# A change to a kernel

A Trainium2 kernel in raw Bass. Each change is traced through the code before it is run; then its result is given, and at the end why.

## The kernel

This version passes the check below. Parts that the changes do not touch are left out, as marked.

~~~python
from contextlib import ExitStack
from functools import partial
import numpy as np
import concourse.bass as bass
from concourse import mybir
ALU = mybir.AluOpType
ACT = mybir.ActivationFunctionType
AX_X = mybir.AxisListType.X
F32 = mybir.dt.float32
F32R = mybir.dt.float32r
I32 = mybir.dt.int32
P = 128
# ... lines 13 to 15 left out
QUARTERS = 4
RAW_SLOTS = 8
Q, K, V, O, G, F = range(6)
def adaln_attention_ffn(nc, x, ids_expert, ids_lora, w_cond, w_qkv, q_w, q_b, k_w, k_b, w_out,
                        w_base, b_base, lora_a, lora_b, w_ffn, b_ffn, ffn_a, ffn_b, gate_w, gate_b, out):
    B, S, D = x.shape
    E = w_cond.shape[0]
    KC = D // P
    NT = B * S // P
    PAIRS = NT // 2
    HEADS = 32
    DH = D // HEADS
    QO = D // QUARTERS
    OB = QO // P
    RANK = lora_a.shape[1]
    N_LORA = lora_a.shape[0]
    MAXR = ffn_a.shape[0]
    NG = gate_w.shape[0]
    AG = MAXR + NG
    R2 = 2 * RANK
    FCH = (D + AG) // 3
# ... lines 37 to 42 stand in the diff
    SCALE = float(DH) ** -0.5
    SLOPES = [float(np.float32(1.0) / np.float32(2.0) ** np.float32((h + 1) * 8.0 / HEADS)) for h in range(HEADS)]
    x_rows = x.rearrange("b s d -> (b s) d").rearrange("(t p) d -> t p d", p=P)
    out_rows = out.rearrange("b s d -> (b s) d").rearrange("(t p) d -> t p d", p=P)
    wc_rows = w_cond.rearrange("e (q ob p) i -> q ob e p i", q=QUARTERS, p=P)
    w_rows = {Q: w_qkv[0:D, :], K: w_qkv[D:2 * D, :], V: w_qkv[2 * D:3 * D, :], O: w_out, G: w_ffn}
    base_cols = w_base.rearrange("(k p) (i n) -> i p k n", p=P, n=P)
    lora_b_rows = lora_b.rearrange("n (o p) r -> n p o r", p=P)
    ffn_b_rows = ffn_b.rearrange("(o p) r -> p o r", p=P)
    def dram(name, chunked):
        return nc.dram_tensor(name, (NT, P, KC, P) if chunked else (NT, P, D), F32).ap()
    xT_d = dram("xT_d", True)
    cT_d = dram("cT_d", True)
    tr_d = {Q: dram("qT_d", True), K: dram("kT_d", True), V: dram("attT_d", True),
            O: dram("x1T_d", True)}
    g_d = nc.dram_tensor("g_d", (NT, R2, 2, FW), F32).ap()
    b_d = nc.dram_tensor("b_d", (FW,), F32).ap()
    act_src = {Q: cT_d, K: cT_d, V: cT_d, O: tr_d[V], F: tr_d[O]}
    with ExitStack() as ctx:
        def sb(name, shape, dt=F32, scope=ctx):
            return scope.enter_context(nc.sbuf_tensor(name, shape, dt))
# ... lines 64 to 67 left out
        ident = sb("ident", [P, P])
        ids_sb = sb("ids_sb", [1, 2 * B], I32)
# ... lines 70 to 75 left out
        seq_mask = sb("seq_mask", [R2, P])
# ... lines 77 to 86 left out
        cT_sb = sb("cT_sb", [P, 2, OB, P], F32, cond)
# ... lines 88 to 95 left out
        la_T = sb("la_T", [P, KC, R2])
        u_seq = sb("u_seq", [R2, P])
        u_st = sb("u_st", [P, P], F32R)
# ... lines 99 to 106 left out
        w_hi = {Q: w0_hi, K: w1_hi, V: w0_hi, O: w1_hi, G: wg_hi, F: w1_hi}
        w_lo = {Q: w0_lo, K: w1_lo, V: w0_lo, O: w1_lo, G: wg_lo, F: w1_lo}
        act_raw = sb("act_raw", [P, 2, KC, P])
# ... lines 110 to 113 left out
        aux = sb("aux", [P, 2, D], F32, until_o)
        tr_sb = sb("tr_sb", [P, 2, KC, P], F32, until_o)
        until_o.close()
        g_out = sb("g_out", [P, 2, FW], F32R)
        bias_row = sb("bias_row", [P, FW])
        over_tr = sb("over_tr", [P, 4 * D - 3 * FW])
# ... lines 120 to 122 left out
        rel = sb("rel", [P, S], F32, attn)
        smax = sb("smax", [P, HEADS], F32, attn)
        ssum = sb("ssum", [P, HEADS], F32, attn)
        attn.close()
        combine = ExitStack()
        bb_row = sb("bb_row", [P, D], F32, combine)
        ident_r = sb("ident_r", [P, P], F32R, combine)
        bias_col = sb("bias_col", [P, KC + 1], F32, combine)
        bias_add = sb("bias_add", [P, KC + 1], F32, combine)
        bias_part = sb("bias_part", [P, KC], F32, combine)
        combine.close()
        gl_st = sb("gl_st", [P, 2, FW], F32R)
        la_raw = sb("la_raw", [R2, D])
        q_in, k_in = (aux[:, n, :].rearrange("p (k n) -> p k n", k=KC) for n in range(2))
        v_nat = tr_sb[:, 0, :, :].rearrange("p k n -> p (k n)")
# ... lines 138 to 144 left out
        xps = [bank(f"xps{n}") for n in range(4)]
        acc3 = [acc[0], acc[1], wps[0]]
# ... lines 147 to 153 left out
        xT_loaded, xs_hi_ready, xs_lo_ready, c_low_ready, c_summed, c_ready, cpair_done, c_turned, cT_ready, cT_stored = (
# ... lines 155 to 158 left out
        act_loaded, act_hi_ready, act_lo_ready = (sem2(n) for n in ("act_loaded", "act_hi_ready", "act_lo_ready"))
        acc_done = [sem2(f"acc_done{c}_") for c in range(3)]
        acc_free = [sem(f"acc_free{c}") for c in range(3)]
        stats_step, var_ready, std_ready = (sem(n) for n in ("stats_step", "var_ready", "std_ready"))
        nat_ready, turned, tr_ready, tr_stored = (sem2(n) for n in ("nat_ready", "turned", "tr_ready", "tr_stored"))
# ... lines 164 to 169 left out
        mask_ready, bb_in, wb_loaded, bias_cleared, bias_add_in, bias_step, bias_col_ready, bias_stored, bias_row_in = (
# ... lines 171 to 173 left out
        ident_r_ready, comb_hi, g_stored = (sem(n) for n in ("ident_r_ready", "comb_hi", "g_stored"))
        la_turned, la_ready = (sem(n) for n in ("la_turned", "la_ready"))
        u_done, u_masked, u_step, u_ready = (sem(n) for n in ("u_done", "u_masked", "u_step", "u_ready"))
        fb_turned, fb_hi_ready, fb_lo_ready = (sem(n) for n in ("fb_turned", "fb_hi_ready", "fb_lo_ready"))
# ... lines 178 to 186 left out
        def over_tiles(eng, main, tail):
            def pair(j):
                main(2 * j + 1, j, 1)
                tail(2 * j, j, 0)
                main(2 * j + 2, j + 1, 0)
                tail(2 * j + 1, j, 1)
            main(0, 0, 0)
            with eng.Fori(0, PAIRS - 2) as j:
                pair(j)
            pair(PAIRS - 2)
            main(NT - 1, PAIRS - 1, 1)
            tail(NT - 2, PAIRS - 1, 0)
        def over_quarters(blocks, tiles, last_tail):
            for q in range(QUARTERS):
                blocks(q, 0)
                if q > 0:
                    last_tail(q - 1)
                blocks(q, 1)
                tiles(q)
            last_tail(QUARTERS - 1)
# ... lines 207 to 239 left out
        def over_last(eng, main, tail):
            def pair(j):
                main(2 * j + 1, j, 1)
                tail(2 * j, j, 0)
                main(2 * j + 2, j + 1, 0)
                tail(2 * j + 1, j, 1)
            main(0, 0, 0)
# ... lines 247 to 249 left out
            main(NT - 1, PAIRS - 1, 1)
            tail(NT - 2, PAIRS - 1, 0)
            tail(NT - 1, PAIRS - 1, 1)
        def uses(p, i):
# ... lines 254 to 263 stand in the diff
            return xps[2:4] if p == Q and b % 2 else wps
        def nothing(*_):
            pass
        def loads(p, b):
            if p < O:
                return KC * (p - 1) + b + 1
            return KC * (p - 1) + 4 * (b + 1) if p == O else KC * (p + 2) + b + 1
        block = ctx.enter_context(nc.Block())
        @block.sync
        def _(sp):
            start(sp, from_one_sp)
            sp.dma_start(ids_sb[0:1, 0:B], ids_expert.rearrange("(a n) -> a n", a=1)).then_inc(ids_in, 16)
            sp.dma_start(ids_sb[0:1, B:2 * B], ids_lora.rearrange("(a n) -> a n", a=1)).then_inc(ids_in, 16)
# ... lines 277 to 279 left out
            def load_block(q, m, s):
                if q == QUARTERS:
                    sp.dma_start(wc_raw[:, s, :], w_rows[Q][s * P:(s + 1) * P, :]).then_inc(wc_loaded[s], 16)
                else:
                    sp.dma_start(wc_raw[:, s, :], wc_rows[q, s % OB, (RAW_SLOTS * m + s) // OB, :, :]).then_inc(wc_loaded[s], 16)
# ... lines 285 to 288 left out
            def load_x(t, u):
                sp.dma_start(x_in[:, u, :, :].rearrange("p k n -> p (k n)"),
                             x_rows[bass.ds(t, 1), :, :].rearrange("a p d -> p (a d)")).then_inc(x_loaded[u], 16)
            def load_xT(q, t, i, u):
                sp.wait_ge(xs_lo_ready[u], PAIRS * q + i)
# ... lines 294 to 303 stand in the diff
                    if q == 0:
                        if not last:
# ... lines 306 to 309 left out
                        sp.dma_start(xT_d[bass.ds(t, 1), :, :, :].rearrange("a p k n -> p (a k n)"),
                                     x_tr[:, u, :, :].rearrange("p k n -> p (k n)")).then_inc(xT_stored[u], 16)
                    elif not last:
# ... lines 313 to 326 stand in the diff
                        sp.wait_ge(wc_turned[banks(s)[1]], turns(q, 0, s) + 1)
                        load_block(q, 1, s)
            def load_w(p, b):
                if not (p == K and isinstance(b, int) and b == 0):
                    sp.wait_ge(w_turned[1], blocks(p, b))
                if isinstance(b, int) and b == KC:
                    sp.dma_start(w_raw[0:MAXR, :], ffn_a).then_inc(w_loaded, 16)
                    sp.dma_start(w_raw[MAXR:AG, :], gate_w).then_inc(w_loaded, 16)
                elif p == O:
                    for g in range(4):
                        src = w_out.rearrange("n (c g d) -> n g c d", g=4, d=DH)[bass.ds(b * P, P), g, :, :]
                        sp.dma_start(w_raw[:, g * KC * DH:(g + 1) * KC * DH].rearrange("p (c d) -> p c d", d=DH), src).then_inc(w_loaded, 16)
                else:
                    sp.dma_start(w_raw[:, :], w_rows[p][bass.ds(b * P, P), :]).then_inc(w_loaded, 16)
            def load_act(p, t, i, u):
                sp.wait_ge(act_lo_ready[u], uses(p, i))
                if p == F and not (isinstance(t, int) and t < 2):
                    sp.wait_ge(u_done, t - 1)
# ... lines 345 to 361 stand in the diff
                sp.dma_start(act_raw[:, u, :, :].rearrange("p k n -> p (k n)"),
                             act_src[p][bass.ds(t, 1), :, :, :].rearrange("a p k n -> p (a k n)")).then_inc(act_loaded[u], 16)
            def load_lora(t, i, u):
                adapters = [sp.value_load(ids_sb[0:1, bass.ds(B + 2 * t + s, 1)], min_val=0, max_val=N_LORA - 1) for s in range(2)]
                if not (isinstance(t, int) and t == 0):
                    sp.wait_ge(la_turned, t)
# ... lines 368 to 374 stand in the diff
                                 g_d[bass.ds(t, 1), :, n % 2, :].rearrange("a r n -> (a r) n")).then_inc(gl_loaded[u], 16)
            def load_base_block(b):
                sp.wait_ge(w_turned[1], blocks(G, KC) + 1)
                if b:
                    sp.wait_ge(bias_step, 3 * b - 2)
                if b == KC:
                    sp.dma_start(w_raw[0:MAXR, :], ffn_a).then_inc(wb_loaded, 16)
# ... lines 382 to 392 stand in the diff
                sp.dma_start(bias_row[:, :], b_d.partition_broadcast(P)).then_inc(bias_row_in, 16)
                for w in range(2):
                    sp.dma_start(ffn_b_nat[:, :, w * MAXR:(w + 1) * MAXR], ffn_b_rows).then_inc(fb_loaded[w], 16)
            def load_qk(t, i, u):
                if not (isinstance(t, int) and t == 0):
                    sp.wait_ge(scores_done, 4 * t)
                sp.wait_ge(tr_stored[u], 16 * (uses(K, i) + 1) + 1)
                for n, (src, loaded) in enumerate(((tr_d[Q], q_loaded), (tr_d[K], k_loaded))):
                    sp.dma_start(aux[:, n, :], src[bass.ds(t, 1), :, :, :].rearrange("a p k n -> p (a k n)")).then_inc(loaded, 16)
            def main(p, t, i, u):
                if not (isinstance(t, int) and t >= NT - 2):
                    load_act(p, t + 2, i + 1, u)
                else:
                    load_act(p + 1, u, 0, u)
                if p == V:
                    if isinstance(t, int) and t == 0:
                        for w in range(2):
                            sp.wait_ge(tr_stored[w], 16 * uses(K, 0) + 1)
                    load_qk(t, i, u)
                if p == O:
                    if isinstance(t, int) and t == 0:
                        sp.wait_ge(scores_done, 4 * NT)
                    sp.wait_ge(acc_free[1], NT * O + t)
                    sp.dma_start(aux[:, u, :], x_rows[bass.ds(t, 1), :, :].rearrange("a p d -> p (a d)")).then_inc(res_loaded[u], 16)
            def main_combine(t, i, u):
                if t + 2 < GT:
                    load_act(G, t + 2, i + 1, u)
                else:
                    load_act(F, u, 0, u)
                if t == 0:
                    for w in range(2):
                        sp.wait_ge(turned[w], uses(V, PAIRS) + 1)
                    sp.dma_start(bb_row[:, :], b_base.partition_broadcast(P)).then_inc(bb_in, 16)
                    sp.wait_ge(bias_cleared, 2)
                    with nc.allow_non_contiguous_dma(reason="biases by column"):
                        sp.dma_start(bias_add[:, 0:KC], b_ffn.rearrange("(k p) -> p k", p=P)).then_inc(bias_add_in, 16)
                        sp.dma_start(bias_add[MAXR:AG, KC:KC + 1], gate_b.rearrange("(p k) -> p k", k=1)).then_inc(bias_add_in, 16)
# ... lines 430 to 442 stand in the diff
                    load_act(F, t + 2, i + 1, u)
                if not (isinstance(t, int) and t == NT - 1):
                    load_lora(t + 1, i + u, 1 - u)
            def prep(p, b):
                if not (isinstance(b, int) and b >= KC - 1):
                    load_w(p + 1, b + 1)
                elif p == O:
                    if b == KC - 1:
                        load_w(G, KC)
                else:
                    load_w(p + 2, 0)
            def tail(p, t, i, u):
                sp.wait_ge(tr_ready[u], uses(p, i) + 2)
                sp.dma_start(tr_d[p][bass.ds(t, 1), :, :, :].rearrange("a p k n -> p (a k n)"),
                               tr_sb[:, 1 if p == V else u, :, :].rearrange("p k n -> p (k n)")).then_inc(tr_stored[u], 16)
            def tail_last(t, i, u):
                sp.wait_ge(acc_free[2], GT + t + 2)
                sp.dma_start(out_rows[bass.ds(t, 1), :, :].rearrange("a p d -> p (a d)"), nat[:, u, :]).then_inc(out_stored[u], 16)
            for s in range(RAW_SLOTS):
# ... lines 462 to 477 stand in the diff
                sp.wait_ge(tr_stored[u], 16 * PAIRS * 4 + 1)
                sp.wait_ge(xT_stored[u], 16 * PAIRS)
        @block.tensor
        def _(pe):
# ... lines 482 to 502 left out
            def turn_c(q, t, j, u):
                pe.wait_ge(c_ready[u], PAIRS * q + j + 1)
                pe.wait_ge(cT_ready[u], PAIRS * q + j + 1)
# ... lines 506 to 508 left out
            def tiles(q):
                def main(t, j, u):
                    if q == 0 and not (isinstance(t, int) and t == NT - 1):
                        turn_x(t + 1, j + u, 1 - u)
                    for s in range(2):
# ... lines 514 to 524 left out
                        last.then_inc(cpair_done[u] if s else cfirst_done, 1)
# ... lines 526 to 531 left out
            for w in range(2):
                pe.wait_ge(cT_ready[w], QUARTERS * PAIRS + 1)
            def turn_w(p, b):
                rows = AG if isinstance(b, int) and b == KC else P
                extra = 16 if rows == AG else 0
                if p == Q:
                    pe.wait_ge(wc_loaded[b], 16 * (2 * QUARTERS + 1))
                else:
                    pe.wait_ge(w_loaded, 16 * loads(p, b) + extra)
                raw = wc_raw[:, b, :] if p == Q else w_raw[0:rows, :]
                for h in range(2):
                    if p != Q:
# ... lines 544 to 546 left out
                    for k in range(4):
                        last = nc.tensor.transpose(w_banks(p, b)[h][:, k * P:k * P + rows],
                                                   raw[:, (4 * h + k) * P:(4 * h + k + 1) * P], ident[0:rows, 0:rows])
                    last.then_inc(w_turned[h], 1)
            def lora_a_in(t):
# ... lines 552 to 573 stand in the diff
                for r in range(2):
# ... lines 575 to 584 stand in the diff
                    return
                half, chunks = step // 4, (2 * (step % 4), 2 * (step % 4) + 1)
                if step == 0:
                    pe.wait_ge(q_loaded, 16 * t + 16)
                    pe.wait_ge(k_loaded, 16 * t + 16)
                    if isinstance(t, int) and t == 0:
                        for w in range(2):
                            pe.wait_ge(tr_ready[w], uses(V, 0) + 1)
                    else:
                        pe.wait_ge(scores_biased, 4 * t + 1)
                if step == 4 and not (isinstance(t, int) and t == 0):
                    pe.wait_ge(tr_ready[1 - u], uses(V, i + u) + 1)
# ... lines 597 to 626 left out
            def main(p, t, i, u):
                pe.wait_ge(act_hi_ready[u], uses(p, i) + 1)
                pe.wait_ge(act_lo_ready[u], uses(p, i) + 1)
                for c in range(2):
                    pe.wait_ge(acc_free[c], NT * p + t + 1)
                    between = nothing
                    if p == V and not (isinstance(t, int) and t == 0):
                        between = partial((score, turn_early)[c], t - 1, i + u - 1, 1 - u)
                    if p == O and isinstance(t, int) and t == 0:
                        between = partial((score, turn_early)[c], NT - 1, PAIRS - 1, 1)
                    products(p, u, c, acc[c][:, :], slice(c * 512, (c + 1) * 512), True, between).then_inc(acc_done[c][u], 1)
            def main_combine(t, i, u):
                pe.wait_ge(act_hi_ready[u], uses(G, i) + 1)
# ... lines 640 to 655 stand in the diff
                for c in range(3):
                    pe.wait_ge(acc_free[c], (tiles_before(F) if c < 2 else GT) + t + 1)
                    products(F, u, c, acc3[c][:, 0:FCH], slice(c * FCH, (c + 1) * FCH), True)
                    if c == 0:
                        pe.wait_ge(u_ready, t + 1)
                        pe.wait_ge(gl_loaded[u], 64 * (i + 1))
                        if not (isinstance(t, int) and t == NT - 1):
                            lora_a_in(t + 1)
                    last = nc.tensor.matmul(acc3[c][:, 0:FCH], u_st[:, :], gl_st[:, u, c * FCH:(c + 1) * FCH],
                                            start=False, stop=True, skip_group_check=True)
                    if c == 0:
                        last.then_inc(ag_done, 1)
                        if not (isinstance(t, int) and t == NT - 1):
                            turn_a(t + 1)
# ... lines 670 to 685 stand in the diff
                if p == V:
                    pe.wait_ge(v_spread, t + 1)
                    pe.wait_ge(tr_ready[1 - u], uses(V, i + u) + 1)
                    def weigh_v(g):
                        pe.wait_ge(pT_ready[g % 2], 2 * t + g // 2 + 2)
                        for n in range(4):
                            hp = 4 * g + n
                            for s in range(2):
                                col = hp // 2 % 4 * P + s * S
                                last = nc.tensor.matmul(xps[2 + hp // 8][S * (hp % 2):S * (hp % 2) + S, col:col + S],
# ... lines 696 to 708 left out
                pe.wait_ge(tr_ready[u], uses(p, i) + 1)
# ... lines 710 to 712 left out
            for b in range(KC):
                turn_w(Q, b)
            over_phases(pe, before, main, prep, tail, nothing)
            before(G)
            over_combine(pe, main_combine, tail)
            before_last()
            over_last(pe, main_last, nothing)
        @block.scalar
        def _(act):
            start(act, from_one_act)
            act.wait_ge(consts_ready, 1)
            def copy_c(q, t, j, u):
# ... lines 725 to 730 stand in the diff
                        act.wait_ge(cpair_done[w], PAIRS * q)
                for s in range(RAW_SLOTS):
                    for h, b in enumerate(banks(s)):
                        act.wait_ge(wc_turned[b], turns(q, m, s) + 1)
                        nc.scalar.activation(wc[:, 4 * m + s // OB, 4 * h:4 * h + 4, 0, s % OB * P:(s % OB + 1) * P],
                                             xps[b][:, :].rearrange("p (k n) -> p k n", k=4), ACT.Copy).then_inc(wc_hi_ready[b], 1)
            def tiles(q):
                def copy_x(t, i, u):
# ... lines 739 to 742 left out
                    nc.scalar.activation(x_tr[:, u, 0:4, :].rearrange("p k n -> p (k n)"), xps[2][:, :], ACT.Copy).then_inc(x_copied_a, 1)
                def split_hi(q, t, i, u):
# ... lines 745 to 750 left out
                    if not (q == 0 and isinstance(t, int) and t < 2):
                        act.wait_ge(cpair_done[u], PAIRS * q + i)
                    nc.scalar.activation(x_st[:, u, :, :, 0, :], x_tr[:, u, :, :].rearrange("p k (s n) -> p k s n", s=2),
                                         ACT.Copy).then_inc(xs_hi_ready[u], 1)
                def main(t, j, u):
                    if not (isinstance(t, int) and t == NT - 1):
                        split_hi(q, t + 1, j + u, 1 - u)
                    elif q < QUARTERS - 1:
                        split_hi(q + 1, 0, 0, 0)
                    for s in range(2):
                        if s:
                            act.wait_ge(cpair_done[u], PAIRS * q + j + 1)
                        else:
                            act.wait_ge(cfirst_done, NT * q + t + 1)
                        if not (q == 0 and isinstance(t, int) and t == 0):
                            act.wait_ge(c_summed[s], NT * q + t)
# ... lines 767 to 773 stand in the diff
                if p == Q and b == 0:
                    for w in range(2):
                        act.wait_ge(cpair_done[w], PAIRS * QUARTERS)
                if isinstance(b, int) and b == 0 and p >= 1:
                    for w in range(2):
                        act.wait_ge(acc_done[1][w], uses(p - 1, 0))
                for h in range(2):
                    act.wait_ge(w_turned[h], blocks(p, b) + 1)
                    cols = slice(0, AG) if last_block else bass.ds(off + b * P, P)
# ... lines 783 to 789 stand in the diff
            def copy_a(t):
# ... lines 791 to 797 stand in the diff
                    act.wait_ge(pT_used[g % 2], (2 * t if g % 2 == 0 else t) + 2)
                elif g == 0:
# ... lines 800 to 802 left out
                nc.scalar.activation(pT_sb[:, g % 2, :, :].rearrange("p a n -> p (a n)"), xps[g % 2][:, :], ACT.Copy).then_inc(pT_ready[g % 2], 1)
            def exponentials(t):
                for g in range(4):
                    act.wait_ge(shifted, 4 * t + g + 1)
                    part = scores[:, 8 * g:8 * g + 8, :]
                    nc.scalar.activation(part, part, ACT.Exp).then_inc(exp_ready, 1)
            def main(p, t, i, u):
# ... lines 810 to 821 left out
                if p in (Q, K):
                    act.wait_ge(var_ready, NT * p + t + 1)
                    nc.scalar.activation(std_rstd[:, 0:1], mean_var[:, 1:2], ACT.Sqrt, bias=eps_col[:, 0:1]).then_inc(std_ready, 1)
            def main_combine(t, i, u):
                if t + 1 < GT:
                    split_act(G, t + 1, i + u, 1 - u)
                else:
                    split_act(F, 0, 0, 0)
# ... lines 830 to 847 stand in the diff
                    copy_a(t + 1)
                act.wait_ge(gate_step, 6 * t + 2)
                nc.scalar.activation(gate[:, 2, :], gate[:, 1, :], ACT.Exp).then_inc(gate_exp, 1)
                act.wait_ge(aT_done, t + 1)
                act.wait_ge(acc_free[2], GT + t + 1)
                nc.scalar.activation(aT_st[:, :], wps[1][:, 0:P], ACT.Copy).then_inc(aT_ready, 1)
            def prep(p, b):
                split_w(p + 1, b)
            def tail(p, t, i, u):
# ... lines 857 to 860 left out
                if p == V:
                    act.wait_ge(tr_stored[1 - u], 16 * uses(p, i + u) + 1)
                else:
                    act.wait_ge(tr_stored[u], 16 * uses(p, i) + 1)
# ... lines 865 to 872 left out
                last.then_inc(tr_ready[u], 1)
            def mid(p, t, i, u):
# ... lines 875 to 883 left out
                for s in range(2):
                    pairs = v_bd[:, s, :, :].rearrange("p (g m) d -> p g m d", g=4)
                    for two in range(2):
                        last = nc.scalar.activation(pairs[two * S:(two + 1) * S, :, :, two * DH:(two + 1) * DH],
# ... lines 888 to 894 stand in the diff
            for b in range(KC):
                split_w(Q, b)
            over_phases(act, nothing, main, prep, tail, mid)
            over_combine(act, main_combine, tail)
            before_last()
            over_last(act, main_last, nothing)
        @block.vector
        def _(dve):
            start(dve, from_one_dve)
            dve.wait_ge(cols_in, 64)
            nc.vector.tensor_scalar(ln_cols[:, 0:2, :], ln_cols[:, 0:2, :], SCALE, None, ALU.mult).then_inc(cols_scaled, 1)
            def copy_blocks(q, m):
                for s in range(RAW_SLOTS):
                    for h, b in enumerate(banks(s)):
                        dve.wait_ge(wc_hi_ready[b], turns(q, m, s) + 1)
                        hi, lo = (wc[:, 4 * m + s // OB, 4 * h:4 * h + 4, a, s % OB * P:(s % OB + 1) * P] for a in range(2))
                        nc.vector.tensor_tensor(lo, xps[b][:, :].rearrange("p (k n) -> p k n", k=4),
                                                hi.bitcast(F32), ALU.subtract).then_inc(wc_lo_ready[b], 1)
            def tiles(q):
                def copy_x(t, i, u):
# ... lines 915 to 919 left out
                    nc.vector.tensor_copy(x_tr[:, u, 4:8, :].rearrange("p k n -> p (k n)"), xps[3][:, :]).then_inc(x_copied_v, 1)
# ... lines 921 to 927 left out
                def main(t, j, u):
# ... lines 929 to 957 left out
            def bias_max(t, g):
                n, part = 4 * t + g, scores[:, 8 * g:8 * g + 8, :]
# ... lines 960 to 963 left out
            def normalize(t, g):
                n, part = 4 * t + g, scores[:, 8 * g:8 * g + 8, :]
# ... lines 966 to 986 left out
            def main(p, t, i, u):
# ... lines 988 to 1013 left out
                if p == O:
                    dve.wait_ge(turned[u], uses(p, i) + 1)
                    if isinstance(t, int) and t == 0:
                        dve.wait_ge(turned[1], uses(O, 0) + 1)
                    dve.wait_ge(res_loaded[u], 16 * i + 16)
                    for c in range(2):
                        dve.wait_ge(acc_done[c][u], uses(p, i) + 1)
                        part = (slice(None), u, slice(c * 512, (c + 1) * 512))
                        nc.vector.tensor_tensor(nat[part], acc[c][:, :], aux[part], ALU.add).then_inc(acc_free[c], 1)
            def base_bias(b):
                n = AG if b == KC else P
                dve.wait_ge(wb_loaded, 16 * (b + 1) + (16 if b == KC else 0))
                nc.vector.tensor_tensor(nat[0:n, 0, :], w_raw[0:n, :], bb_row[0:n, :], ALU.mult).then_inc(bias_step, 1)
# ... lines 1027 to 1030 left out
            def main_combine(t, i, u):
                if t == 0:
                    for w in range(2):
                        dve.wait_ge(turned[w], uses(V, PAIRS) + 1)
                    nc.vector.tensor_copy(ident_r[:, :], ident[:, :]).then_inc(ident_r_ready, 1)
                    nc.vector.memset(bias_col[:, :], 0.0).then_inc(bias_cleared, 1)
                    nc.vector.memset(bias_add[:, :], 0.0).then_inc(bias_cleared, 1)
# ... lines 1038 to 1045 stand in the diff
                    dve.wait_ge(bias_cleared, 2)
                    for w in range(2):
                        dve.wait_ge(turned[w], uses(O, PAIRS) + 1)
                if t <= KC:
                    base_bias(t)
                if t == KC:
                    dve.wait_ge(bias_add_in, 32)
                    dve.wait_ge(bias_step, 3 * KC + 3)
                    nc.vector.tensor_tensor(bias_col[:, 0:KC], bias_col[:, 0:KC], bias_add[:, 0:KC], ALU.add).then_inc(bias_col_ready, 1)
                    nc.vector.tensor_tensor(bias_col[0:AG, KC:KC + 1], bias_col[0:AG, KC:KC + 1], bias_add[0:AG, KC:KC + 1], ALU.add).then_inc(bias_col_ready, 1)
            def before_last():
                for r in range(2):
                    dve.wait_ge(fb_hi_ready, 2)
                    nc.vector.tensor_tensor(fb_lo[:, 0, r * 512:(r + 1) * 512], xps[2 + r][:, :],
                                            fb_hi[:, 0, r * 512:(r + 1) * 512].bitcast(F32), ALU.subtract).then_inc(fb_lo_ready, 1)
                dve.wait_ge(bias_row_in, 16)
# ... lines 1062 to 1068 stand in the diff
                nc.vector.tensor_copy(u_st[0:R2, :], u_seq[:, :]).then_inc(u_step, 1)
                nc.vector.tensor_copy(u_st[R2:2 * R2, :], u_seq[:, :]).then_inc(u_step, 1)
                dve.wait_ge(u_step, 3 * t + 2)
                nc.vector.tensor_tensor(u_st[2 * R2:3 * R2, :], u_seq[:, :], u_st[0:R2, :].bitcast(F32), ALU.subtract).then_inc(u_step, 1)
# ... lines 1073 to 1086 stand in the diff
                nc.vector.tensor_tensor(ag[:, :], acc[0][:, 0:AG], bias_row[:, 0:AG], ALU.add).then_inc(ag_ready, 1)
                dve.wait_ge(ag_ready, t + 1)
                nc.vector.tensor_reduce(gate[:, 0, 0:1], ag[:, MAXR:AG], AX_X, ALU.max).then_inc(gate_step, 1)
                dve.wait_ge(gate_step, n + 1)
                nc.vector.tensor_scalar(gate[:, 1, :], ag[:, MAXR:AG], gate[:, 0, 0:1], None, ALU.subtract).then_inc(gate_step, 1)
# ... lines 1092 to 1094 left out
                nc.vector.tensor_tensor(gate[:, 4, 0:1], gate[:, 3, 0:1], gate[:, 3, 1:2], ALU.mult).then_inc(gate_step, 1)
                dve.wait_ge(gate_step, n + 4)
                nc.vector.tensor_tensor(gate[:, 5, 0:1], gate[:, 4, 0:1], gate[:, 3, 2:3], ALU.mult).then_inc(gate_step, 1)
# ... lines 1098 to 1101 left out
                nc.vector.tensor_scalar(a_msk[:, 32:64], ag[:, 32:64], gate[:, 5, 0:1], None, ALU.mult).then_inc(gate_step, 1)
# ... lines 1103 to 1117 left out
        def _(pool):
# ... lines 1119 to 1130 left out
            for q in range(QUARTERS):
                def main(t, j, u):
# ... lines 1133 to 1158 left out
            def shift(t):
                for g in range(4):
                    part = scores[:, 8 * g:8 * g + 8, :]
                    pool.wait_ge(max_ready, 4 * t + g + 1)
                    nc.gpsimd.tensor_tensor(part, part, smax[:, 8 * g:8 * g + 8].unsqueeze(2).to_broadcast([P, 8, S]), ALU.subtract).then_inc(shifted, 1)
            def main(p, t, i, u):
# ... lines 1165 to 1211 left out
~~~

## The check

Each version is built for the chip and then run in the instruction-level simulator with its race detector on. The run must end, and the outputs must be finite and agree with the reference within bounds. A version can fail by a data race, a semaphore race, a deadlock, NaN or inf, wrong values, a read of memory that it has not written, or a refusal by the build. The simulator fills memory that was never written with NaN and refuses most reads of bytes that still belong to an earlier tile. The race detector takes semaphore waits and drains, with what follows from them, as order. Queue order serves between TensorE's matmuls and transposes, except in the row-tile case below; on another engine it does not order a compute instruction's write after an earlier compute instruction's read, whatever the distance. It also counts as data races, when nothing orders them, two engines on one PSUM bank and 32-partition quadrant, reads included; two matmuls from different row tiles of one tiling mode into one bank and quadrant; and two Pool instructions in which different Q7 cores both read or both write the same 16 partitions, the cores being counted from each operand's start partition. A wait on an engine's compute instruction covers its earlier compute instructions. Most reads of SBUF or PSUM bytes last written under another tensor's name are refused, padding included.

## Change 1, to the kernel above

~~~diff
--- before.py
+++ after.py
@@ -37,6 +37,8 @@
     FW = D + AG
     LT = B * RANK // P
     GT = KC + LT
+    ADAPTER_TILES = {2 + 2 * a: a for a in range(LT)}
+    COLUMN_TILES = {t: n for n, t in enumerate(t for t in range(GT) if t not in ADAPTER_TILES)}
     assert S * 2 == P and FCH * 3 == D + AG and 4 * R2 == P and 2 * MAXR == P and NG == 4
     assert RAW_SLOTS == KC and E * OB == 2 * RAW_SLOTS and OB == 2 and E == 8
     assert D % 512 == 0 and NT % 2 == 0 and HEADS * S == 2048
@@ -254,10 +256,10 @@
             return PAIRS * min(p, G) + (GT // 2 if p == F else 0) + i
         def tiles_before(p):
             return NT * min(p, G) + (GT if p == F else 0)
-        def acts_in(p, i):
-            if p == G and i >= KC // 2:
-                return 16 * (uses(G, KC // 2) + P // RANK * (i - KC // 2 + 1))
-            return 16 * (uses(p, i) + 1 + (LT // 2 * (P // RANK - 1) if p == F else 0))
+        def acts_in(p, i, u):
+            last = GT if p == F else 2 * i + u if p == G else -1
+            adapters = sum(t % 2 == u and t <= last for t in ADAPTER_TILES)
+            return 16 * (uses(p, i) + 1 + (P // RANK - 1) * adapters)
         def blocks(p, b):
             return KC * p + b
         def w_banks(p, b):
@@ -294,10 +296,6 @@
                 sp.wait_ge(xT_stored[u], 16 * PAIRS)
                 sp.dma_start(x_tr[:, u, :, :].rearrange("p k n -> p (k n)"),
                              xT_d[bass.ds(t, 1), :, :, :].rearrange("a p k n -> p (a k n)")).then_inc(xT_loaded[u], 16)
-            def store_c(q, t, j, u):
-                sp.wait_ge(cT_ready[u], PAIRS * q + j + 2)
-                sp.dma_start(cT_d[bass.ds(t, 1), :, OB * q:OB * q + OB, :].rearrange("a p k n -> p (a k n)"),
-                             cT_sb[:, u, :, :].rearrange("p k n -> p (k n)")).then_inc(cT_stored[u], 16)
             def tiles(q):
                 def main(t, j, u):
                     last = isinstance(t, int) and t >= NT - 2
@@ -313,14 +311,15 @@
                         load_xT(q, t + 2, j + 1, u)
                     if last and q < QUARTERS - 1:
                         load_xT(q + 1, u, 0, u)
-                    if last and q == QUARTERS - 1:
-                        load_act(Q, u, 0, u)
                     if isinstance(t, int):
                         load_next(q, {0: (2, 3), NT - 3: (4, 5), NT - 2: (6,), NT - 1: (7,)}[t])
+                    if q == QUARTERS - 1 and isinstance(t, int) and t == NT - 1:
+                        for w in range(2):
+                            load_act(Q, w, 0, w)
                 load_next(q, (0, 1))
                 if q == QUARTERS - 1:
                     load_w(K, 0)
-                over_tiles(sp, main, partial(store_c, q))
+                over_tiles(sp, main, nothing)
             def reload(q, m):
                 if m == 0:
                     for s in range(RAW_SLOTS):
@@ -345,17 +344,18 @@
                 if p == Q and isinstance(t, int) and t < 2:
                     for w in range(2):
                         sp.wait_ge(xs_lo_ready[w], PAIRS * QUARTERS)
+                        sp.wait_ge(cpair_done[w], PAIRS * QUARTERS)
                     sp.wait_ge(cT_stored[u], 16 * (PAIRS * (QUARTERS - 1) + 1) + 1)
                 if p == O:
                     sp.wait_ge(tr_stored[u], 16 * (uses(V, i) + 1) + 1)
                 if p == F:
                     sp.wait_ge(tr_stored[u], 16 * (uses(O, i) + 1) + 1)
                 if p == G:
-                    if t < KC:
-                        sp.dma_start(act_raw[:, u, :, :], base_cols[t, :, :, :]).then_inc(act_loaded[u], 16)
+                    if t in COLUMN_TILES:
+                        sp.dma_start(act_raw[:, u, :, :], base_cols[COLUMN_TILES[t], :, :, :]).then_inc(act_loaded[u], 16)
                         return
                     for n in range(P // RANK):
-                        adapter = sp.value_load(ids_sb[0:1, bass.ds(B + P // RANK * (t - KC) + n, 1)], min_val=0, max_val=N_LORA - 1)
+                        adapter = sp.value_load(ids_sb[0:1, bass.ds(B + P // RANK * ADAPTER_TILES[t] + n, 1)], min_val=0, max_val=N_LORA - 1)
                         sp.dma_start(act_raw[:, u, :, n * RANK:(n + 1) * RANK],
                                      lora_b_rows[bass.ds(adapter, 1), :, :, :].rearrange("a p o r -> p (a o) r")).then_inc(act_loaded[u], 16)
                     return
@@ -368,7 +368,9 @@
                 for s, n in enumerate(adapters):
                     sp.dma_start(la_raw[s * RANK:(s + 1) * RANK, :],
                                  lora_a[bass.ds(n, 1), :, :].rearrange("a r i -> (a r) i")).then_inc(la_loaded[s], 16)
-                if not (isinstance(t, int) and t < 2):
+                if isinstance(t, int) and t < 2:
+                    sp.wait_ge(g_stored, 16 * LT)
+                else:
                     sp.wait_ge(acc_done[2][u], GT // 2 + i)
                 for n in range(4):
                     sp.dma_start(gl_st[n * R2:(n + 1) * R2, u, :].bitcast(F32),
@@ -382,11 +384,12 @@
                     sp.dma_start(w_raw[MAXR:AG, :], gate_w).then_inc(wb_loaded, 16)
                 else:
                     sp.dma_start(w_raw[:, :], w_ffn[b * P:(b + 1) * P, :]).then_inc(wb_loaded, 16)
-            def spread_bias():
+            def store_bias():
                 sp.wait_ge(bias_col_ready, 2)
                 with nc.allow_non_contiguous_dma(reason="a bias column to a row"):
                     sp.dma_start(b_d[AG:FW].rearrange("(k p) -> p k", p=P), bias_col[:, 0:KC]).then_inc(bias_stored, 16)
                     sp.dma_start(b_d[0:AG].rearrange("(p k) -> p k", k=1), bias_col[0:AG, KC:KC + 1]).then_inc(bias_stored, 16)
+            def spread_bias():
                 sp.wait_ge(bias_stored, 32)
                 for w in range(2):
                     sp.wait_ge(tr_stored[w], 16 * uses(O, PAIRS) + 1)
@@ -430,13 +433,17 @@
                 if t <= KC:
                     load_base_block(t)
                 if t == KC + 1:
+                    store_bias()
+                if t - 1 in ADAPTER_TILES:
+                    store_lora(t - 1)
+                if t == GT - 2:
                     spread_bias()
-                if t > KC:
-                    store_lora(t - 1)
+                    load_lora(0, 0, 0)
             def store_lora(t):
                 for c in range(3):
                     sp.wait_ge(acc_free[c], (NT * G if c < 2 else 0) + t + 2)
-                sp.dma_start(g_d[4 * (t - KC):4 * (t - KC) + 4, :, :, :].rearrange("t r a n -> (t r) a n"),
+                n = ADAPTER_TILES[t]
+                sp.dma_start(g_d[4 * n:4 * n + 4, :, :, :].rearrange("t r a n -> (t r) a n"),
                              g_out[:, :, :].bitcast(F32)).then_inc(g_stored, 16)
             def main_last(t, i, u):
                 if not (isinstance(t, int) and t >= NT - 2):
@@ -462,16 +469,12 @@
                 load_block(0, 0, s)
             for u in range(2):
                 load_x(u, u)
-            over_quarters(reload, tiles, lambda q: store_c(q, NT - 1, PAIRS - 1, 1))
+            over_quarters(reload, tiles, nothing)
             for u in range(2):
                 sp.wait_ge(cT_stored[u], 16 * QUARTERS * PAIRS + 1)
                 sp.wait_ge(w_turned[u], KC)
             over_phases(sp, nothing, main, prep, tail, nothing)
             over_combine(sp, main_combine, tail)
-            store_lora(GT - 1)
-            sp.wait_ge(g_stored, 16 * LT)
-            sp.wait_ge(bias_col_ready, 2)
-            load_lora(0, 0, 0)
             over_last(sp, main_last, tail_last)
             for u in range(2):
                 sp.wait_ge(out_stored[u], 16 * PAIRS + 1)
@@ -552,22 +555,25 @@
                 for s in range(2):
                     pe.wait_ge(la_loaded[s], 16 * t + 16)
                 if not (isinstance(t, int) and t == 0):
-                    pe.wait_ge(u_masked, t)
                     pe.wait_ge(la_ready, t)
+                else:
+                    pe.wait_ge(tr_ready[0], uses(O, PAIRS) + 1)
             def turn_a(t):
                 for k in range(KC):
-                    last = nc.tensor.transpose(xps[2][:, k * R2:(k + 1) * R2], la_raw[:, k * P:(k + 1) * P], ident[0:R2, 0:R2])
+                    last = nc.tensor.transpose(xps[0][:, k * R2:(k + 1) * R2], la_raw[:, k * P:(k + 1) * P], ident[0:R2, 0:R2])
                 last.then_inc(la_turned, 1)
             def lora_u(t, u):
                 pe.wait_ge(la_ready, t + 1)
+                if not (isinstance(t, int) and t == 0):
+                    pe.wait_ge(u_masked, t)
                 for k in range(KC):
-                    last = nc.tensor.matmul(xps[2][0:R2, 256:256 + P], la_T[:, k, :], act_raw[:, u, k, :],
+                    last = nc.tensor.matmul(xps[1][0:R2, 0:P], la_T[:, k, :], act_raw[:, u, k, :],
                                             start=(k == 0), stop=(k == KC - 1))
                 last.then_inc(u_done, 1)
             def before(p):
                 for h in range(2):
                     pe.wait_ge(w_lo_ready[h], blocks(p + 1, 1 if p == G else 0))
-            def before_last():
+            def turn_ffn_b():
                 for w in range(2):
                     pe.wait_ge(fb_loaded[w], 16)
                     pe.wait_ge(tr_ready[w], uses(O, PAIRS) + 1)
@@ -575,10 +581,8 @@
                     for o in range(4):
                         last = nc.tensor.transpose(xps[2 + r][:, o * P:(o + 1) * P], ffn_b_nat[:, 4 * r + o, :], ident[:, :])
                 last.then_inc(fb_turned, 1)
-                pe.wait_ge(fb_lo_ready, 2)
-                lora_a_in(0)
-                turn_a(0)
-                pe.wait_ge(act_loaded[0], acts_in(F, 0))
+            def before_last():
+                pe.wait_ge(act_loaded[0], acts_in(F, 0, 0))
                 lora_u(0, 0)
             def score(t, i, u, step):
                 if step >= 8:
@@ -640,16 +644,22 @@
                 pe.wait_ge(act_lo_ready[u], uses(G, i) + 1)
                 if t == 0:
                     pe.wait_ge(ident_r_ready, 1)
+                n = COLUMN_TILES.get(t, 0)
                 for c in range(3):
                     pe.wait_ge(acc_free[c], (NT * G if c < 2 else 0) + t + 1)
-                    first, end = (max(c * FCH, min((c + 1) * FCH, AG + n * P)) for n in (t, t + 1))
-                    plain = t >= KC or first == end
+                    first, end = (max(c * FCH, min((c + 1) * FCH, AG + m * P)) for m in (n, n + 1))
+                    plain = t not in COLUMN_TILES or first == end
                     last = products(G, u, c, acc3[c][:, 0:FCH], slice(c * FCH, (c + 1) * FCH), True)
                     if not plain:
                         last = nc.tensor.matmul(acc3[c][:, first - c * FCH:end - c * FCH], ident_r[:, :],
-                                                ident_r[:, first - AG - t * P:end - AG - t * P],
+                                                ident_r[:, first - AG - n * P:end - AG - n * P],
                                                 start=False, stop=True, skip_group_check=True)
                     last.then_inc(acc_done[c][u], 1)
+                    if t == GT - 1 and c == 0:
+                        lora_a_in(0)
+                        turn_a(0)
+                    if t == GT - 1 and c == 1:
+                        turn_ffn_b()
             def main_last(t, i, u):
                 pe.wait_ge(act_hi_ready[u], uses(F, i) + 1)
                 pe.wait_ge(act_lo_ready[u], uses(F, i) + 1)
@@ -670,16 +680,18 @@
                     if c == 1:
                         pe.wait_ge(a_ready, 2 * t + 2)
                         nc.tensor.transpose(wps[1][:, 0:P], a_parts[:, :, :].rearrange("p a r -> p (a r)"), ident[:, :]).then_inc(aT_done, 1)
-                if not (isinstance(t, int) and t == NT - 1):
-                    pe.wait_ge(act_loaded[1 - u], acts_in(F, i + u))
-                    lora_u(t + 1, 1 - u)
                 pe.wait_ge(aT_ready, t + 1)
+                if isinstance(t, int) and t == 0:
+                    pe.wait_ge(fb_lo_ready, 2)
                 for c in range(3):
                     first = AG if c == 0 else 0
                     for n, w in enumerate((fb_hi, fb_lo)):
                         last = nc.tensor.matmul(acc3[c][:, first:FCH], aT_st[:, :], w[:, 0, c * FCH + first - AG:(c + 1) * FCH - AG],
                                                 start=False, stop=(n == 1), skip_group_check=True)
                     last.then_inc(acc_done[c][u], 1)
+                if not (isinstance(t, int) and t == NT - 1):
+                    pe.wait_ge(act_loaded[1 - u], acts_in(F, i + u, 1 - u))
+                    lora_u(t + 1, 1 - u)
             def prep(p, b):
                 turn_w(p + 1, b)
             def tail(p, t, i, u):
@@ -725,6 +737,13 @@
                 act.wait_ge(c_turned[u], PAIRS * q + j + 2)
                 act.wait_ge(cT_stored[u], 16 * (PAIRS * q + j) + 1)
                 nc.scalar.activation(cT_sb[:, u, :, :].rearrange("p o n -> p (o n)"), wps[u][:, 0:QO], ACT.Copy).then_inc(cT_ready[u], 1)
+            def store_c(q, t, j, u):
+                act.wait_ge(cT_ready[u], PAIRS * q + j + 2)
+                act.dma_start(cT_d[bass.ds(t, 1), :, OB * q:OB * q + OB, :].rearrange("a p k n -> p (a k n)"),
+                              cT_sb[:, u, :, :].rearrange("p k n -> p (k n)")).then_inc(cT_stored[u], 16)
+            def close_c(q, t, j, u):
+                copy_c(q, t, j, u)
+                store_c(q, t, j, u)
             def copy_blocks(q, m):
                 if q > 0 and m == 0:
                     for w in range(2):
@@ -767,7 +786,7 @@
                         nc.scalar.activation(c_low[:, s, :, :].rearrange("p a n -> p (a n)"), acc[s][S:P, :], ACT.Copy).then_inc(c_low_ready[s], 1)
                 if q == 0:
                     split_hi(0, 0, 0, 0)
-                over_tiles(act, main, partial(copy_c, q))
+                over_tiles(act, main, partial(close_c, q))
             def split_w(p, b):
                 last_block = isinstance(b, int) and b == KC
                 n, off = (AG, 0) if last_block else (P, AG if p == G else 0)
@@ -783,7 +802,7 @@
                     nc.scalar.activation(w_hi[p][:, 4 * h:4 * h + 4, cols],
                                          w_banks(p, b)[h][:, :].rearrange("p (k n) -> p k n", k=4)[:, :, 0:n], ACT.Copy).then_inc(w_hi_ready[h], 1)
             def split_act(p, t, i, u):
-                act.wait_ge(act_loaded[u], acts_in(p, i))
+                act.wait_ge(act_loaded[u], acts_in(p, i, u))
                 c = 2 if p == F or p == G and not (isinstance(i, int) and i == 0) else 1
                 act.wait_ge(acc_done[c][u], uses(p, i) - (uses(G, 0) if c == 2 else 0))
                 nc.scalar.activation(act_hi[:, u, :, :], act_raw[:, u, :, :], ACT.Copy).then_inc(act_hi_ready[u], 1)
@@ -791,7 +810,7 @@
                 act.wait_ge(la_turned, t + 1)
                 if not (isinstance(t, int) and t == 0):
                     act.wait_ge(u_done, t)
-                nc.scalar.activation(la_T[:, :, :].rearrange("p k r -> p (k r)"), xps[2][:, 0:KC * R2], ACT.Copy).then_inc(la_ready, 1)
+                nc.scalar.activation(la_T[:, :, :].rearrange("p k r -> p (k r)"), xps[0][:, 0:KC * R2], ACT.Copy).then_inc(la_ready, 1)
             def copy_probs(t, i, u, g):
                 act.wait_ge(pT_done, 4 * t + g + 1)
                 if g >= 2:
@@ -830,18 +849,20 @@
                 for c in range(3):
                     act.wait_ge(acc_done[c][u], (uses(G, 0) if c < 2 else 0) + i + 1)
                     part = slice(c * FCH, (c + 1) * FCH)
-                    if t >= KC and c == 0:
-                        for w in range(2):
-                            act.wait_ge(tr_stored[w], 16 * uses(O, PAIRS) + 1)
-                        if t > KC:
-                            act.wait_ge(g_stored, 16 * (t - KC))
-                    dst = w_hi[F][:, t, part] if t < KC else g_out[:, 0, part]
+                    if t in ADAPTER_TILES and c == 0:
+                        if ADAPTER_TILES[t] == 0:
+                            for w in range(2):
+                                act.wait_ge(tr_stored[w], 16 * uses(O, PAIRS) + 1)
+                        else:
+                            act.wait_ge(g_stored, 16 * ADAPTER_TILES[t])
+                    dst = w_hi[F][:, COLUMN_TILES[t], part] if t in COLUMN_TILES else g_out[:, 0, part]
                     nc.scalar.activation(dst, acc3[c][:, 0:FCH], ACT.Copy).then_inc(comb_hi, 1)
+                    if t == GT - 1 and c == 0:
+                        copy_a(0)
             def before_last():
                 act.wait_ge(fb_turned, 1)
                 for r in range(2):
                     nc.scalar.activation(fb_hi[:, 0, r * 512:(r + 1) * 512], xps[2 + r][:, :], ACT.Copy).then_inc(fb_hi_ready, 1)
-                copy_a(0)
             def main_last(t, i, u):
                 if not (isinstance(t, int) and t == NT - 1):
                     split_act(F, t + 1, i + u, 1 - u)
@@ -888,7 +909,7 @@
                                                     heads[s * S:(s + 1) * S, :, :, two, :], ACT.Copy)
                 last.then_inc(v_spread, 1)
             act.wait_ge(cols_scaled, 1)
-            over_quarters(copy_blocks, tiles, lambda q: copy_c(q, NT - 1, PAIRS - 1, 1))
+            over_quarters(copy_blocks, tiles, lambda q: close_c(q, NT - 1, PAIRS - 1, 1))
             for w in range(2):
                 act.wait_ge(cpair_done[w], QUARTERS * PAIRS)
             split_act(Q, 0, 0, 0)
@@ -1038,8 +1059,8 @@
                 for c in range(3):
                     dve.wait_ge(comb_hi, 3 * t + c + 1)
                     part = slice(c * FCH, (c + 1) * FCH)
-                    hi = w_hi[F][:, t, part] if t < KC else g_out[:, 0, part]
-                    lo = w_lo[F][:, t, part] if t < KC else g_out[:, 1, part]
+                    hi = w_hi[F][:, COLUMN_TILES[t], part] if t in COLUMN_TILES else g_out[:, 0, part]
+                    lo = w_lo[F][:, COLUMN_TILES[t], part] if t in COLUMN_TILES else g_out[:, 1, part]
                     nc.vector.tensor_tensor(lo, acc3[c][:, 0:FCH], hi.bitcast(F32), ALU.subtract).then_inc(acc_free[c], 1)
                 if t == 0:
                     dve.wait_ge(bb_in, 16)
@@ -1062,7 +1083,7 @@
                 split_u(0, 0, 0)
             def split_u(t, i, u):
                 dve.wait_ge(u_done, t + 1)
-                nc.vector.tensor_tensor(u_seq[:, :], xps[2][0:R2, 256:256 + P], seq_mask[:, :], ALU.mult).then_inc(u_masked, 1)
+                nc.vector.tensor_tensor(u_seq[:, :], xps[1][0:R2, 0:P], seq_mask[:, :], ALU.mult).then_inc(u_masked, 1)
                 dve.wait_ge(u_masked, t + 1)
                 if not (isinstance(t, int) and t == 0):
                     dve.wait_ge(acc_done[2][1 - u], GT // 2 + i + u)
@@ -1073,14 +1094,14 @@
                 nc.vector.tensor_tensor(u_st[3 * R2:4 * R2, :], u_seq[:, :], u_st[0:R2, :].bitcast(F32), ALU.subtract).then_inc(u_ready, 1)
             def main_last(t, i, u):
                 gates(t)
-                if not (isinstance(t, int) and t == NT - 1):
-                    split_u(t + 1, i + u, 1 - u)
                 dve.wait_ge(out_stored[u], 16 * i + 1)
                 for c in range(3):
                     dve.wait_ge(acc_done[c][u], (uses(F, 0) if c < 2 else GT // 2) + i + 1)
                     first = AG if c == 0 else 0
                     nc.vector.tensor_tensor(nat[:, u, c * FCH + first - AG:(c + 1) * FCH - AG], acc3[c][:, first:FCH],
                                             bias_row[:, c * FCH + first:(c + 1) * FCH], ALU.add).then_inc(acc_free[c], 1)
+                if not (isinstance(t, int) and t == NT - 1):
+                    split_u(t + 1, i + u, 1 - u)
             def gates(t):
                 n = 6 * t
                 dve.wait_ge(ag_done, t + 1)
~~~

### Trace

1. The hunks in order.
 - Constants: `ADAPTER_TILES` puts adapter tiles at t = 2, 4, ...; `COLUMN_TILES` numbers the remaining t.
 - `acts_in` gains `u`, and counts eight DMAs for each adapter tile on that slot.
 - `store_c` moves from SP to ACT, behind `copy_c`; touches `cT_sb`, `cT_ready`, `cT_stored`.
 - `load_act(Q)` is issued after both last tiles and gains a `cpair_done` wait.
 - G loads are indexed through the two new maps.
 - `load_lora` waits `g_stored` for t < 2 before writing `gl_st`.
 - `spread_bias` splits into `store_bias` (t = KC+1) and `spread_bias` (t = GT-2).
 - `main_combine` on SP now issues `store_lora` mid-run, and `load_lora(0, 0, 0)` at t = GT-2.
 - The SP tail block after `over_combine` is removed.
 - PE: the la transposes go to `xps[0]`, u to `xps[1]`; `turn_ffn_b` and `turn_a(0)` move into tile GT-1; `lora_u(t+1)` moves to the end of `main_last`.
 - ACT: `copy_a(0)` moves into tile GT-1; `g_out` and `w_hi[F]` are picked by the maps. DVE: the same picks, and `split_u` comes later.

2. Sizes. From the asserts, `4 * R2 == P` gives R2 = 32 and RANK = 16; MAXR = 64, AG = 68, KC = 8. `RAW_SLOTS == KC`, so D = 1024, FW = 1092, FCH = 364. LT = B/8; B is not printed. LT = 4 gives NT = 16, GT = 12, adapter tiles 2, 4, 6, 8, and column tiles 0, 1, 3, 5, 7, 9, 10, 11 numbered 0 to 7.

3. Does `acts_in` count properly? All adapters are even, so u = 0. Slot 0 of G at t = 2 (i = 1) expects 16*(uses+1+7): one earlier G load plus eight DMAs. At t = 10 the count is 7*4 extra. For F, u = 0 has 28 extra and u = 1 has none. These match eight `then_inc(act_loaded[u], 16)` for each adapter tile and one for each column tile. Closed.

4. Does `store_c` on ACT order its read of `cT_sb`? It waits `cT_ready[u] >= PAIRS*q+j+2`, which the copy just issued increments. The next copy waits `cT_stored[u]` at `16 * (PAIRS * q + j) + 1`, and that store was issued earlier on the same ACT queue. Closed by those two waits.

5. Does the adapter store on SP deadlock? ACT at tile 4 waits `g_stored >= 16`. SP issues that store at t = 3, after `load_act(G, 5)`, which needs tile 3's split (made in ACT's t = 2 trip), and after `load_base_block(3)`, which needs `bias_step >= 7`, the first operation of `base_bias(2)`. Then `acc_free` must reach base + 4, reached after DVE's tile 2. None needs ACT's t = 4. The last adapter, tile 8, is stored at t = 9, before the `g_stored >= 64` wait at t = 10. Closed for LT = 4.

6. `g_out` is now written at t = 2 and lies over `aux` and `tr_sb`. ACT waits `tr_stored[w] >= 16*uses(O, PAIRS)+1` first, and DVE's half follows through `comb_hi`. The order within `over_combine` is left out, so where O's last tail falls is not visible. Nothing wrong is shown.

7. `store_bias` at t = 9 precedes `spread_bias` at t = 10 when LT = 4. With LT = 2, GT-2 = 8 would precede KC+1 = 9 and SP would wait on `bias_stored` for ever. The printed lines do not fix B; this is noted only as a condition.

8. What memory does the early `load_lora(0, 0, 0)` write? It writes `la_raw` and `gl_st[:, 0, :]`. Allocation runs: `combine = ExitStack()`, then `bb_row` (4096 bytes per partition), `ident_r` (512), `bias_col`, `bias_add`, `bias_part`; then `combine.close()`, and only then `gl_st = sb("gl_st", [P, 2, FW], F32R)`. The region is reused from its base, in the way that `over_tr` with `4 * D - 3 * FW` pads a reused region. Slot 0 of `gl_st` is 1092*4 = 4368 bytes, bytes 0 to 4367. `ident_r` is at 4096 to 4607. So slot 0 covers `ident_r` columns 0 to 67 on every partition, since the four DMAs fill partitions 0 to 127.

9. Is `ident_r` still read then? The PE lines `nc.tensor.matmul(acc3[c][:, first - c * FCH:end - c * FCH], ident_r[:, :], ident_r[:, first - AG - n * P:end - AG - n * P], ...)` run for every tile in `COLUMN_TILES`. With LT = 4, t = 10 is n = 6 and t = 11 is n = 7. For n = 7, c = 2: first = max(728, 964) = 964 and end = 1092, so columns 0 to 127 are read as moving operand and all of `ident_r` as stationary operand. The old order put columns at t = 0 to 7 and adapters last, so the identity was dead long before the load.

10. Does any SP wait hold the load until those matmuls have finished? In SP's `main_combine(10)`:
 - `load_act(F, 0, 0, 0)` waits `act_lo_ready[0] >= uses(F, 0)`: tile 10's split, which PE's tile 10 itself waits for, so it lies before those matmuls.
 - `load_act` for F also waits `tr_stored` of O, which is earlier.
 - `spread_bias` waits `bias_stored` and `tr_stored`: the bias path of t <= 8.
 - `load_lora` waits `g_stored >= 16*LT`. The last store needs `acc_free` after tile 8, so it orders PE only through tile 8.
 - For t = 0 the `la_turned` and `acc_done[2]` waits are skipped.
 Tiles 10 and 11 are therefore unordered with the DMA into `gl_st`. PE waits for the load only in the other sense: `lora_a_in(0)`, issued after tile 11's c = 0, waits `la_loaded`, whose DMAs SP issues before the `gl_st` ones. It does not wait `gl_loaded`.

11. The removed block held the matching order: `store_lora(GT - 1)`, then `sp.wait_ge(g_stored, 16 * LT)` after the last combine tile, and `sp.wait_ge(bias_col_ready, 2)`, a guard that fits exactly this overlay with `bias_col`. In the new version `bias_stored` replaces the last for slot 0, but nothing replaces the first for `ident_r`. The Trainium skill's architecture page treats engines as independent streams ordered only by semaphores, so SP's DMA and PE's reads have no order.

12. Remaining places. Slot 1 of `gl_st` is loaded in SP's `main_last(0)`, after `load_act(F, 2, ...)` waits `u_done >= 1`; `lora_u(0)` follows tile 11 on PE, so that one is ordered. `turn_a(0)` and `copy_a(0)` in tile 11 use `xps[0]` and need `la_loaded`, issued at t = 10: no cycle. `turn_a(t+1)` waits `la_ready`, so `xps[0]` has been copied. `u_masked` now guards `xps[1]` in `lora_u`. `fb_lo_ready` is waited before `fb_lo` is used at t = 0. These close.

13. Weighing: the certain fault is the write of `gl_st[:, 0, :]` against PE's `ident_r` reads in tiles 10 and 11, with no semaphore path between them. It could also corrupt the identity, or be refused as bytes of another tensor if the DMA landed first, but the unordered pair exists on every schedule. The LT = 2 deadlock depends on an unprinted size and ranks below. The forecast is a data race in SBUF.

Verdict before the run: it fails with a data race (chance of passing: 5 in 100).

### Result

The version failed with a data race.

~~~text
RaceCondition: Single-core race (core 0)
WRITE(gl_st) without proper synchronization with prior op READ(ident_r) which is PE instruction #8096, but this WRITE is only synchronized with PE instructions through #8022. The current op is SDMA packets on HWDGE queue of SP (qSPDynamicHW) engines 0,1,2,3,4,5,6,7,8,9,10,11,12,13,14,15 (#457 on engine 0).
Prior Instruction I-9338 :  PE Matmult out=[dt.float32@wps0_set:[[512, 128], [1, 108]]] in=[dt.float32r@ident_r_set+20:[[128, 128], [1, 108]], dt.float32r@ident_r_set:[[128, 128], [1, 128]]] start_tensor_calc=False stop_tensor_calc=True tile_size=(128, 128) tile_position=(0, 0)  update:S[acc_done2_1]++1
Current Instruction I-1375 :  SP DMACopy wait:S[g_stored]>=64 out=[dt.float32@gl_st_set:[[2184, 32], [1, 1092]]] in=[dt.float32@g_d_set:[[2184, 32], [1, 1092]]] queue=qSPDynamicHW mode=Copy oob_is_err=True cce_op=AluOpType.bypass single_packet=False ant_dge_precooked=True  update:S[gl_loaded0]+=16
~~~

## Trying a fix

Steps 8 to 10 found this fault. The prior read, `ident_r_set+20` with 108 columns, is c = 2 of n = 5, tile 9, incrementing `acc_done2_1`; the current DMA's `g_stored>=64` orders only tile 8. Tiles 10 and 11 share it. A wait on tile 11's last product covers all three.

~~~diff
--- before.py
+++ after.py
@@ -371,4 +371,5 @@
                 if isinstance(t, int) and t < 2:
                     sp.wait_ge(g_stored, 16 * LT)
+                    sp.wait_ge(acc_done[2][1], GT // 2)
                 else:
                     sp.wait_ge(acc_done[2][u], GT // 2 + i)
~~~

With GT = 12, `acc_done[2][1]` reaches 6 at tile 11, after every `ident_r` read. The `la_raw` and `ffn_b_nat` loads are issued before the wait, and tile 11's activations at t = 9, so PE can reach c = 2 without SP: no cycle. `fb_turned` and the F load do not depend on the held DMA either. The remaining risk is a second fault in the reordered `main_last`, which the first run may not have reached; the printed waits there close. Chance of passing: 84 in 100.

The patched version passed the check.

The pass confirms that waiting for tile 11 is enough and closes no cycle; it was not run on a chip. The patch cures the fault. It gives up the slot-0 overlap with tiles 9 to 11 and holds back `load_act(F, 1, 0, 1)`, issued next on SP; the held load could instead follow it. For t = 1 the wait adds no order: `load_act` for tile 2 already waits `u_done`, after tile 11.

## Why change 1 failed

The deciding rule comes from the code and the message: an overwriting DMA is ordered after another engine's compute reads only where the waits ahead of it on its issuing engine cover them, and none covered column tiles 9 to 11. In the earlier passing kernel, columns were tiles 0 to 7, adapters came last, and the load followed `store_lora(GT - 1)`. On a chip. A run could go wrong: the skill's architecture page says unsynchronised access to the same memory is a real hazard.

The trace in hindsight. Steps 8 to 10 decided it: the byte overlay, then the search for an SP wait covering the late identity matmuls. Step 10 derives an order only through tile 8, yet concludes "Tiles 10 and 11 are therefore unordered", repeated in step 13; column tile 9 belongs with them. Step 11's "a guard that fits exactly this overlay with `bias_col`" is wrong for slot 0, the overlay in question: `bias_col` starts no lower than byte 4608, outside slot 0, which ends at 4367. It lies under slot 1; for slot 0 that guard covers the reads of `bb_row`. The result settles LT = 4, so step 7's LT = 2 deadlock does not arise; that case is not run, and the patched version leaves its order alone. Step 6 rested on left-out lines.

To carry over. When accesses to a tensor move later, or a write to a tensor laid over its bytes moves earlier, recheck the overlay: the overwriting access must be ordered after every access to the old tensor on those bytes. Where one engine's compute instructions make those accesses, an order after the last one is enough.
